# A change to a kernel

A Trainium2 kernel in raw Bass. Each change is traced through the code before it is run; then its result is given, and at the end why.

## The inputs

From the reference program:

~~~python
kernel_name = 'mk_cond_seq_d2_seqx_r8_16bda9'
~~~

The reference program's inputs, by name, type and shape:

~~~text
x: float32 [4, 256, 256]
cond_2048: float32 [4, 256]
pos_BxS: int32 [4, 256]
mask_1x1xSxS_ff0: float32 [1, 1, 256, 256]
mask_Bx1xSxS_bf1: bool [4, 1, 256, 256]
L0_cond_Wqkv: float32 [768, 256]
L0_cond_q_bias: float32 [256]
L0_cond_v_bias: float32 [256]
L0_cond_scale_mul_log: float32 [1, 16, 1, 1]
L0_cond_Wproj: float32 [256, 256]
L0_cond_bproj: float32 [256]
L0_cond_Wada: float32 [1536, 256]
L0_cond_bada: float32 [1536]
L0_cond_Wfc1: float32 [1024, 256]
L0_cond_bfc1: float32 [1024]
L0_cond_Wfc2: float32 [256, 1024]
L0_cond_bfc2: float32 [256]
L1_cond_norm_w: float32 [256, 256]
L1_cond_qkv_w: float32 [768, 256]
L1_cond_scale: float32 [4]
L1_cond_out_w: float32 [256, 256]
~~~

## The kernel

This version passes the check below. Parts that the changes do not touch are left out, as marked.

~~~python
from contextlib import ExitStack
import numpy as np
import concourse.bass as bass
from concourse import mybir
F32 = mybir.dt.float32
F32R = mybir.dt.float32r
BF16 = mybir.dt.bfloat16
I32 = mybir.dt.int32
ALU = mybir.AluOpType
ACT = mybir.ActivationFunctionType
AX = mybir.AxisListType
P = 128
B, L, C = 4, 256, 256
NT = B * L // P
TB = L // P
FC = C // P
H0, D0 = 16, C // 16
PAIRS = H0 // 2
SLOT = 64
H1, D1 = 4, C // 4
HID = 4 * C
HC = HID // P
LN_EPS = 1e-6
LOG100 = float(np.log(np.float32(100.0)))
NEG = -1e30
RING = 3
R_QK, R_V, R_PF, R_GAM, R_SML, R_SC = 0, 512, 768, 1280, 1792, 1808
R_END = 1812
ORDER = [(name, *map(int, filter(None, rest.split(".")))) for name, _, rest in (word.partition(":") for word in """
const_sel silu const_v zeros:0 stats0:0 norm0:0 ada split_wqkv0 normed0:0 head_scales split0:0 stats0:1
const_stack square0:0.0 square0:0.1 stats0:2 norm0:1 root0:0 qk0:0.0 qk0:0.1 sums0:0 normed0:1 zeros:1 split0:1
norm0:2 ada_rest stats0:3 v0:0 v0:1 unit0:0.0 unit0:0.1 normed0:2 square0:1.0 qk0:1.0 square0:1.1 root0:1
lo0:0.0 lo0:0.1 qk0:1.1 hi0:0.0 hi0:0.1 bias_count sums0:1 square0:2.0 turnk0:0.0 turnq0:0.0 turnq0:0.1 flag
split0:2 turnk0:0.1 gamma_rows max0:0.0 v0:2 max0:0.1 norm0:3 gamma:0 gamma:1 gamma:2 gamma:3 hi0:1.0
square0:2.1 hi0:1.1 unit0:1.0 unit0:1.1 max0:0.2 lo0:1.0 lo0:1.1 qk0:2.0 qk0:2.1 max0:0.3 max0:0.4 max0:0.5
turnk0:1.0 normed0:3 sums0:2 max0:0.6 max0:0.7 neg0:0 turnq0:1.0 turnq0:1.1 split0:3 shift0:0 split_wproj
turnk0:1.1 unit0:2.0 unit0:2.1 qk0:3.0 qk0:3.1 max0:1.0 score0:0.0 score0:0.1 max0:1.1 hi0:2.0 score0:0.2
max0:1.2 score0:0.3 max0:1.3 mask hi0:2.1 lo0:2.0 value0:0.0 max0:1.4 score0:0.4 score0:0.5 lo0:2.1 take0:0.0
max0:1.5 value0:0.1 max0:1.6 score0:0.6 score0:0.7 root0:2 max0:1.7 neg0:1 turnq0:2.0 out0:0.0 turnq0:2.1
shift0:1 square0:3.0 sums0:3 turnk0:2.0 turnk0:2.1 value0:0.2 value0:0.3 take0:0.1 max0:2.0 score0:1.0 max0:2.1
score0:1.1 square0:3.1 max0:2.2 score0:1.2 score0:1.3 unit0:3.0 hi0:3.0 max0:2.3 value0:1.0 max0:2.4 score0:1.4
xbias0:0 score0:1.5 unit0:3.1 hi0:3.1 max0:2.5 out0:0.1 value0:1.1 max0:2.6 take0:1.0 score0:1.6 score0:1.7
lo0:3.0 heads0:0 take0:1.1 root0:3 max0:2.7 neg0:2 heads0_lo:0 value0:1.2 value0:1.3 shift0:2 lo0:3.1 turnk0:3.0
proj0:0 turnq0:3.0 turnq0:3.1 turnk0:3.1 stats1:0 out0:1.0 out0:1.1 score0:2.0 max0:3.0 score0:2.1 max0:3.1
heads0:1 max0:3.2 score0:2.2 max0:3.3 score0:2.3 max0:3.4 score0:2.4 max0:3.5 score0:2.5 xbias1:0 xbias0:1
xbias1:1 heads0_lo:1 max0:3.6 value0:2.0 norm1:0 value0:2.1 max0:3.7 neg0:3 take0:2.0 xbias0:2 score0:2.6
split_w1 v0:3 score0:2.7 shift0:3 proj0:1 stats1:1 value0:2.2 value0:2.3 take0:2.1 score0:3.0 score0:3.1
out0:2.0 out0:2.1 score0:3.2 heads0_lo:2 score0:3.3 heads0:2 value0:3.0 value0:3.1 normed1:0 take0:3.0 norm1:1
xbias1:2 score0:3.4 score0:3.5 proj0:2 stats1:2 score0:3.6 score0:3.7 split_w2 value0:3.2 value0:3.3 split1:0
take0:3.1 out0:3.0 normed1:1 out0:3.1 split1:1 heads0_lo:3 norm1:2 fc1:0.0 xbias0:3 xbias1:3 fc1:0.1 fc1:0.2
heads0:3 fc1:0.3 gelu:0.0 gelu:0.1 gelu:0.2 gelu:0.3 fc1:1.0 fc1:1.1 proj0:3 stats1:3 split1:2 normed1:2 fc1:1.2
fc1:1.3 norm1:3 gelu:1.0 gelu:1.1 gelu:1.2 split_wqkv1 split_wout1 fc2:0 stats2:0 normed1:3 square1:0.0
square1:0.1 norm2:0 gelu:1.3 fc1:2.0 cos:0.0 fc1:2.1 cos:0.1 gelu:2.0 split1:3 fc1:2.2 gelu:2.1 split2:0 fc1:2.3
normed2:0 gelu:2.2 gelu:2.3 fc2:1 stats2:1 qk1:0.0 qk1:0.1 rsums1:0 norm2:1 fc2:2 root1:0 fc1:3.0 stats2:2
fc1:3.1 gelu:3.0 gelu:3.1 norm2:2 normed2:1 fc1:3.2 split2:1 gelu:3.2 cos:1.0 fc1:3.3 gelu:3.3 rope:0.0 v1:0
rope:0.1 normed2:2 qk1:1.0 square1:1.0 square1:1.1 split2:2 fc2:3 stats2:3 rsums1:1 turn1:0.0 max1:0.0 max1:0.1
qk1:1.1 turn1:0.1 score1:0.0 score1:0.1 norm2:3 exp1:0.0 rope:1.0 rope:1.1 diag1:0.0 v1:1 rsums1:2 qk1:2.0 v1:2
diag1:0.1 qk1:2.1 turn1:1.0 turn1:1.1 max1:1.0 normed2:3 exp1:0.1 turnp1:0.0 score1:1.0 score1:1.1 split2:3
rope:2.0 cos:1.1 turnp1:0.1 exp1:1.0 rope:2.1 qk1:3.0 qk1:3.1 diag1:1.0 max1:1.1 value1:0 turn1:2.0 rsums1:3
diag1:1.1 turn1:2.1 heads1_lo:0 exp1:1.1 root1:1 square1:2.0 square1:2.1 cos:2.0 heads1:0 turnp1:1.0 cos:2.1
score1:2.0 max1:2.0 score1:2.1 max1:2.1 turnp1:1.1 rope:3.0 rope:3.1 diag1:2.0 v1:3 exp1:2.0 value1:1 turn1:3.0
exp1:2.1 proj1:0 diag1:2.1 turn1:3.1 turnp1:2.0 turnp1:2.1 root1:2 heads1:1 heads1_lo:1 square1:3.0 max1:3.0
max1:3.1 diag1:3.0 score1:3.0 score1:3.1 square1:3.1 cos:3.0 value1:2 diag1:3.1 exp1:3.0 exp1:3.1 proj1:1
heads1_lo:2 heads1:2 turnp1:3.0 turnp1:3.1 root1:3 heads1_lo:3 proj1:2 value1:3 proj1:3 cos:3.1 heads1:3
""".split())]
FIRST_SCORE = min(i for i, step in enumerate(ORDER) if step[0] == "max0")
AFTER_SCORES = max(i for i, step in enumerate(ORDER) if step[0] == "score0") + 1
def units_of(step):
    name, b = step[0], step[1] if len(step) > 1 else None
    i = step[2] if len(step) > 2 else None
# ... lines 71 to 104 left out
        return [(("qk1", tiles[i]), "act")]
# ... lines 106 to 115 left out
    def __init__(self, order):
        self.number, self.emptied = {}, {}
        counts = {"dve": 0, "act": 0}
        for step in order:
            for key, engine in units_of(step):
                assert key not in self.number, key
                self.number[key] = len(self.number)
                counts[engine] += 1
                self.emptied[key] = (engine, counts[engine])
        self.keys = list(self.number)
def positions(order, kinds):
    out = {}
    for step in order:
        if step[0] in kinds:
            out[(kinds.index(step[0]), step[1])] = len(out)
    return out
def build(nc, x, wqkv, wproj, wada, wfc1, wfc2, wnorm, wqkv1, wout1, cols, rows, rope, bias, mask, out):
# ... lines 133 to 136 left out
    with ExitStack() as ctx:
        def sb(name, shape, dt=F32):
            return ctx.enter_context(nc.sbuf_tensor(name, shape, dt))
        def sem(name):
            return ctx.enter_context(nc.semaphore(name))
# ... lines 142 to 159 left out
        o_raw = sb("o_raw", [P, 2, 2 * L])
# ... lines 161 to 167 left out
        ident = sb("ident", [P, P])
# ... lines 169 to 171 left out
        silu = sb("silu", [P, 3, FC * B])
# ... lines 173 to 190 left out
        sums1 = sb("sums1", [P, 2, H1])
        inv1 = sb("inv1", [P, 2, H1])
        cnt = sb("cnt", [P, 1])
        flag = sb("flag", [1, 1], I32)
# ... lines 195 to 212 left out
        gelu_u = ps[:, 0:2].rearrange("p c a b n -> p (c a b n)").rearrange("p (s n) -> p s n", s=4)
        turned1 = (gam[:, :, 0:C],
                   vs[:, 0:2].rearrange("p s t h d -> p (s t) (h d)")[:, :, C:2 * C])
        weights_q = (ps[:, 2], ps[:, 3])
        weights_k = (ps[:, 0:2].rearrange("p s i k n -> p s (i k) n"),
                     stage_b[:, :].rearrange("p (k h n) -> p k h n", k=TB, h=H1))
        diag = o_raw[:, :, :].rearrange("p s (h n) -> p s h n", h=H1)
        v1 = vs[:, :, :, :, :].rearrange("p s t h d -> p s t (h d)")[:, :, :, 0:C]
        psx = ctx.enter_context(nc.psum_tensor("psx", [P, 2, 2, TB, L], F32))
        ring = ctx.enter_context(nc.psum_tensor("ring", [P, RING, 512], F32))
        pv = ctx.enter_context(nc.psum_tensor("pv", [P, 512], F32))
        s_col, s_row, s_bias, s_mask, s_rope, s_norm, s_wada, s_wada2, s_wq, s_wp, s_w1, s_w2, s_wq1, s_wo = (
            sem(f"in_{n}") for n in ("col", "row", "bias", "mask", "rope", "norm", "wada", "wada_rest", "wq", "wp",
# ... lines 226 to 230 left out
        ring_full = sem("ring_full")
# ... lines 232 to 246 left out
        nm_ready, shp_ready, shift_in = sem("negmax_ready"), sem("shift_ready"), sem("shift_in")
        s_full, exp_done = sem("scores_full"), sem("exp_done")
        pv_full, pv_taken = sem("pv_full"), sem("pv_taken")
        at_ready = sem("heads_ready")
        sq1_ready, seed1_ready, rn1_ready = sem("sq1_ready"), sem("seed1_ready"), sem("rn1_ready")
        cos_done, rope_done = sem("cos_done"), sem("rope_done")
        max1_ready, diag_ready, heads1_hi = sem("max1_ready"), sem("diag_ready"), sem("heads1_hi")
        h_hi_ready, h_lo_ready = sem("h_hi_ready"), sem("h_lo_ready")
        s_out = sem("out_stored")
        dve_step, pool_step = sem("vector_step"), sem("pool_step")
        block = ctx.enter_context(nc.Block())
        def full(key):
            return ring_full, ring_plan.number[key] + 1
        def emptied(key):
            engine, value = ring_plan.emptied[key]
            return (ring_dve if engine == "dve" else ring_act), value
        def bank(key):
            return ring[:, ring_plan.number[key] % RING, :]
        def previous_in_bank(key):
            n = ring_plan.number[key] - RING
            return ring_plan.keys[n] if n >= 0 else None
        def stepper(eng, s):
            count = [0]
            def step(ins):
                count[0] += 1
                ins.then_inc(s, 1)
                eng.wait_ge(s, count[0])
            return step
        def last_matmul_of_norm(kind, b):
            return [("v", b), ("f1", b, HC // 2 - 1), ("v1", b)][kind]
        norm_at = norm_keys
        @block.sync
        def _(sp):
            x_v = x.rearrange("(t p) c -> p t c", p=P)
            def load_x(b):
                sp.dma_start(xs[:, TB * b:TB * b + TB, :], x_v[:, TB * b:TB * b + TB, :])\
                  .then_inc(s_x[b], 16)
# ... lines 284 to 286 left out
            def load_wada(a, b_, arrived):
                sp.dma_start(wada_sb[:, :, a:b_], wada_v[:, :, a:b_]).then_inc(arrived, 16)
            load_wada(2 * C, 3 * C, s_wada)
            load_wada(4 * C, 5 * C, s_wada)
            sp.dma_start(stage_b[:, 0:FC * 3 * C].rearrange("p (f n) -> p f n", f=FC),
                         wqkv.rearrange("(f p) n -> p f n", p=P)).then_inc(s_wq, 16)
            sp.dma_start(row[:, :], rows.to_broadcast([P, R_END])).then_inc(s_row, 16)
            load_wada(3 * C, 4 * C, s_wada2)
            load_wada(5 * C, 6 * C, s_wada2)
# ... lines 296 to 302 left out
            sp.dma_start(bias_sb[:, :, :], bias.rearrange("(t p) k -> p t k", p=P)).then_inc(s_bias, 16)
            sp.dma_start(rope_sb[:, :, :, :], rope.rearrange("(t p) s d -> p t s d", p=P)).then_inc(s_rope, 16)
            sp.dma_start(mask_u8, mask.rearrange("b (t p) k -> p b t k", p=P)).then_inc(s_mask, 16)
            def shift_rows(b):
                sp.wait_ge(*emptied(("shT", b)))
                for par in range(2):
                    sp.dma_start(qstk[SLOT * par + 48:SLOT * par + 50, b % 2, :, :].bitcast(F32),
                                 shs[2 * PAIRS * par:2 * PAIRS * (par + 1), :]).then_inc(shift_in, 16)
            shift_rows(0)
            sp.wait_ge(*full(("gam_rows",)))
# ... lines 313 to 335 left out
        def _(pool):
# ... lines 337 to 346 left out
            def rstd_of(kind, b):
                pool.wait_ge(stats_ready, stat_no[(kind, b)] + 1)
                g.tensor_tensor(rstd[:, kind, b, :], ve[:, kind, b, :], half_neg[:, 0:TB], ALU.pow)\
                 .then_inc(rstd_ready, 1)
            def inverse_root(seeded, b, n):
                pool.wait_ge(seeded, b + 1)
                y, x_, t = rn[:, :, 0:n], ss[:, :, 0:n], nt[:, :, 0:n]
                for _ in range(3):
                    step(g.tensor_tensor(t, x_, y, ALU.mult))
                    step(g.tensor_tensor(t, t, y, ALU.mult))
                    step(g.tensor_scalar(t, t, -0.5, 1.5, ALU.mult, ALU.add))
                    step(g.tensor_tensor(y, y, t, ALU.mult))
            for step_ in ORDER:
# ... lines 360 to 396 left out
                if name == "xbias0":
                    tiles = slice(TB * b, TB * b + TB)
                    pool.wait_ge(*emptied(("gam", b)))
                    pool.wait_ge(xh_ready, norm_no[(0, b)] + 1)
                    if b >= 1:
                        pool.wait_ge(x2b_ready, b)
                    step(g.tensor_tensor(term, gam[:, b, 0:C], row[:, R_PF:R_PF + C], ALU.mult))
                    g.tensor_tensor(xs[:, tiles, :], xs[:, tiles, :], term.unsqueeze(1).to_broadcast([P, TB, C]),
                                    ALU.add).then_inc(xb_ready, 1)
                if name == "xbias1":
                    tiles = slice(TB * b, TB * b + TB)
                    pool.wait_ge(xb_ready, b + 1)
                    step(g.tensor_tensor(term, gam[:, b, C:2 * C], row[:, R_PF + C:R_PF + 2 * C], ALU.mult))
                    pool.wait_ge(x2_ready, b + 1)
                    g.tensor_tensor(xs[:, tiles, :], x2[:, tiles, :], term.unsqueeze(1).to_broadcast([P, TB, C]),
                                    ALU.add).then_inc(x2b_ready, 1)
                if name == "split_w1":
                    pool.wait_ge(w_hi, 3)
                    g.tensor_tensor(w1_lo, stage_a[:, 0:FC * HID].rearrange("p (f n) -> p f n", f=FC),
                                    w1_hi, ALU.subtract).then_inc(w_lo_p, 1)
                if name == "split_w2":
                    pool.wait_ge(w_hi, 4)
                    g.tensor_tensor(w2_lo, stage_b[:, :].rearrange("p (f n) -> p f n", f=HC),
                                    w2_hi, ALU.subtract).then_inc(w_lo_p, 1)
                if name == "split_wqkv1":
                    pool.wait_ge(w_hi, 5)
                    g.tensor_tensor(wqkv_lo[:, :, :], stage_a[:, 0:FC * 3 * C].rearrange("p (f n) -> p f n", f=FC),
                                    wqkv_hi[:, :, :], ALU.subtract).then_inc(w_lo_p, 1)
                if name == "split_wout1":
                    pool.wait_ge(w_hi, 6)
                    g.tensor_tensor(wo_lo[:, :, :], stage_b[:, 0:FC * C].rearrange("p (f n) -> p f n", f=FC),
                                    wo_hi[:, :, :], ALU.subtract).then_inc(w_lo_p, 1)
                if name == "square1":
                    t = TB * b + i_
                    pool.wait_ge(*emptied(("qk1", t)))
                    if t >= TB:
                        pool.wait_ge(*full(("T1", t - TB)))
                    g.tensor_tensor(qn[:, t % TB, :], qk[:, t % TB, :], qk[:, t % TB, :], ALU.mult)\
                     .then_inc(sq1_ready, 1)
                if name == "root1":
                    inverse_root(seed1_ready, b, 2 * H1)
                    g.tensor_tensor(rn[:, :, 0:2 * H1], rn[:, :, 0:2 * H1],
                                    sqs[:, :].unsqueeze(1).to_broadcast([P, TB, 2 * H1]), ALU.mult).then_inc(rn1_ready, 1)
                if name == "cos":
                    t = TB * b + i_
                    if t == 0:
                        pool.wait_ge(s_rope, 16)
                        pool.wait_ge(w_hi, 5)
                        pool.wait_ge(w_lo_p, 3)
                    pool.wait_ge(*emptied(("qk1", t)))
                    if t >= TB:
                        pool.wait_ge(rope_done, t - TB + 1)
                    g.tensor_tensor(rope_a[:, t % 2, :].rearrange("p (g d) -> p g d", d=D1 // 2),
                                    qk[:, t % TB, :].rearrange("p (g d) -> p g d", d=D1 // 2),
                                    rope_sb[:, t % TB, 0:1, :].to_broadcast([P, 4 * H1, D1 // 2]),
                                    ALU.mult).then_inc(cos_done, 1)
                if name == "head_scales":
                    pool.wait_ge(s_row, 16)
                    g.tensor_tensor(sqs[:, 0:H1], row[:, R_SC:R_SC + H1], half_pos[:, 0:H1], ALU.pow)
                    step(g.tensor_tensor(sqs[:, H1:2 * H1], row[:, R_SC:R_SC + H1], half_pos[:, 0:H1], ALU.pow))
        @block.scalar
        def _(act):
            a = nc.scalar
            def split_hi(s, amount, dst, src):
                act.wait_ge(s, amount)
                a.activation(dst, src, ACT.Copy).then_inc(w_hi, 1)
# ... lines 463 to 482 left out
            def exps(n, free):
                act.wait_ge(s_full, n + 1)
                if free:
                    act.wait_ge(pv_full, free)
                a.activation(ps[:, n % 4], psx[:, n % 2], ACT.Exp).then_inc(exp_done, 1)
            def take_heads(key, read_before):
                act.wait_ge(*full(key))
                act.wait_ge(*full(read_before))
                src = bank(key).rearrange("p (f n) -> p f n", f=FC)
                a.activation(at[:, :, :], src, ACT.Copy)
                a.activation(at_hi[:, :, :], src, ACT.Copy).then_inc(ring_act, 1)
            def take_o(b, u):
                k = 2 * b + u
                act.wait_ge(pv_full, 4 * b + 2 * u + 2)
                if k >= 2:
                    act.wait_ge(*full(("oT", (k - 2) // 2, k % 2)))
                else:
                    act.wait_ge(const_ready, 4)
                    act.wait_ge(flag_ready, 1)
                    act.wait_ge(rows_ready, 1)
                a.activation(o_raw[:, k % 2, :], pv[:, :], ACT.Copy).then_inc(pv_taken, 1)
            for step_ in ORDER:
                name, b = step_[0], step_[1] if len(step_) > 1 else None
                i_ = step_[2] if len(step_) > 2 else None
                if name == "silu":
                    act.wait_ge(s_col, 16)
                    a.activation(silu[:, 0, :], col[:, 0:FC * B], ACT.Exp, scale=-1.0).then_inc(silu_exp, 1)
                if name == "head_scales":
                    act.wait_ge(sml_min, 1)
# ... lines 512 to 585 left out
                if name == "gelu":
                    n = (HC // 2) * b + i_
                    act.wait_ge(*emptied(("f1", b, i_)))
                    if b == 0:
                        act.wait_ge(s_full, PAIRS * B)
                    if b == 1:
                        act.wait_ge(*full(("kT", NT - 1, 1)))
# ... lines 593 to 596 left out
                if name == "qk1":
                    t = TB * b + i_
                    act.wait_ge(*full(("qk1", t)))
                    if t < TB:
                        act.wait_ge(qn_ready, NT)
                    else:
                        act.wait_ge(cos_done, t - TB + 1)
                        act.wait_ge(rope_done, t - TB + 1)
                    a.activation(qk[:, t % TB, :], bank(("qk1", t)), ACT.Copy).then_inc(ring_act, 1)
                if name == "v1":
                    act.wait_ge(*full(("v1", b)))
                    if b >= 3:
                        act.wait_ge(pv_full, 4 * B + b - 2)
                    a.activation(v1[:, b % 3, :, :], bank(("v1", b)).rearrange("p (t n) -> p t n", t=TB), ACT.Copy)\
                     .then_inc(ring_act, 1)
                if name == "turn1":
                    t = TB * b + i_
                    act.wait_ge(*full(("T1", t)))
                    if i_ == 0:
                        if b == 0:
                            act.wait_ge(x2_ready, B)
                        if b >= 2:
                            act.wait_ge(s_full, PAIRS * B + 2 * (b - 1))
                    a.activation(turned1[b % 2][:, :, i_ * P:i_ * P + P], bank(("T1", t)).rearrange("p (c n) -> p c n", c=4),
                                 ACT.Copy).then_inc(ring_act, 1)
                if name == "exp1":
                    m = 2 * b + i_
                    act.wait_ge(max1_ready, m + 1)
                    if m >= 2:
                        act.wait_ge(*full(("P1", (m - 2) // 2, m % 2, 1)))
                        act.wait_ge(diag_ready, m - 1)
                    n = PAIRS * B + m
                    for i in range(2):
                        for f in range(FC):
                            ins = a.activation(weights_q[m % 2][:, i, f, :], psx[:, n % 2, i, f, :], ACT.Exp,
                                               bias=nm1[:, m % 2, 2 * i + f:2 * i + f + 1],
                                               accum_out=sums1[:, m % 2, 2 * i + f:2 * i + f + 1])
                    ins.then_inc(exp_done, 1)
                if name == "turnp1":
                    key = ("P1", b, i_, 0)
# ... lines 637 to 645 left out
                if name == "heads1":
                    act.wait_ge(pv_full, 4 * B + b + 1)
                    act.wait_ge(*full(("pj", B - 1) if b == 0 else ("po", b - 1)))
                    a.activation(at_hi[:, :, :], pv[:, :].rearrange("p (f n) -> p f n", f=FC), ACT.Copy)\
                     .then_inc(heads1_hi, 1)
        @block.tensor
        def _(pe):
            mm = nc.tensor.matmul
            def claim(key):
                before = previous_in_bank(key)
                if before is not None:
                    pe.wait_ge(*emptied(before))
                return bank(key)
            def three(dst, lhs, rhs, start, stop):
                mm(dst, lhs[0], rhs[0], start=start, stop=False)
                mm(dst, lhs[0], rhs[1], start=False, stop=False)
                return mm(dst, lhs[1], rhs[0], start=False, stop=stop)
            def transposes(dst, sources, idt=None):
                for i, src in enumerate(sources):
                    last = nc.tensor.transpose(dst[:, i * P:(i + 1) * P], src, ident[:, :])
                return last
            def adaptive(dst, chunks):
                for j in chunks:
                    for f in range(FC):
                        last = mm(dst[:, B * j:B * j + B], wada_sb[:, f, 2 * C + j * P:2 * C + (j + 1) * P],
                                  silu[:, 2, f * B:(f + 1) * B], start=(f == 0), stop=(f == FC - 1))
                return last
            def norm_transposed(kind, b):
                key = ("xT", kind, b)
                dst = claim(key)
                pe.wait_ge(xh_ready, norm_no[(kind, b)] + 1)
                transposes(dst, [xh[:, t, f * P:(f + 1) * P] for f in range(FC) for t in range(TB)])\
                    .then_inc(ring_full, 1)
            def operand(kind, b, f, tok):
                s = norm_no[(kind, b)] % 2
                return xm_hi[:, s, f, tok], xm_lo[:, s, f, tok]
            def qk_products(kind, b, i, key):
                pe.wait_ge(xm_ready, norm_no[(kind, b)] + 1)
                dst = claim(key)
                for f in range(FC):
                    last = three(dst, operand(kind, b, f, slice(i * P, i * P + P)),
                                 (wqkv_hi[:, f, 0:2 * C], wqkv_lo[:, f, 0:2 * C]), f == 0, f == FC - 1)
                last.then_inc(ring_full, 1)
            def v_products(kind, b, key):
                dst = claim(key)
                pe.wait_ge(xm_ready, norm_no[(kind, b)] + 1)
                for i in range(TB):
                    tok = slice(i * P, i * P + P)
                    for f in range(FC):
                        last = three(dst[:, i * C:(i + 1) * C], operand(kind, b, f, tok),
                                     (wqkv_hi[:, f, 2 * C:3 * C], wqkv_lo[:, f, 2 * C:3 * C]), f == 0, f == FC - 1)
                last.then_inc(ring_full, 1)
            def max_scores(b, qc, p, with_bias):
                key = ("mx", b, qc, p)
                dst = claim(key)
                if (qc, p) == (0, 0):
                    for w in ("qT", "kT"):
                        pe.wait_ge(*emptied((w, TB * b + 1, 1)))
                last = mm(dst, qstk[:, b % 2, p, qc * P:(qc + 1) * P], kstk[:, b % 2, 2 * p:2 * p + 2, :],
                          start=True, stop=not with_bias)
                if with_bias:
                    for i in range(2):
                        last = mm(dst[:, i * L:(i + 1) * L], ident[:, :], bias_sb[:, qc, :], start=False, stop=(i == 1))
                last.then_inc(ring_full, 1)
            def shift_transposed(b):
                dst = claim(("shT", b))
                pe.wait_ge(shp_ready, b + 1)
                for qc in range(TB):
                    last = nc.tensor.transpose(dst[0:4 * PAIRS, qc * P:(qc + 1) * P],
                                               shp[:, qc, :, :, :].rearrange("p a j h -> p (a j h)"), ident[:, :])
                last.then_inc(ring_full, 1)
# ... lines 717 to 747 left out
            def output_token_major(b, u):
                key = ("oT", b, u)
                dst = claim(key)
                pe.wait_ge(pv_taken, 2 * b + u + 1)
                k = 2 * b + u
                transposes(dst, [o_raw[:, k % 2, i * P:(i + 1) * P] for i in range(4)]).then_inc(ring_full, 1)
            def heads_transposed(b, key, source):
                dst = claim(key)
                pe.wait_ge(*emptied(source))
                transposes(dst, [o_tok[:, t, f * P:(f + 1) * P] for f in range(FC) for t in range(TB)])\
                    .then_inc(ring_full, 1)
            def project(key, n, w):
                dst = claim(key)
                pe.wait_ge(at_ready, n + 1)
                for i in range(TB):
                    tok = slice(i * P, i * P + P)
                    for f in range(FC):
                        last = three(dst[:, i * C:(i + 1) * C], (at_hi[:, f, tok], at_lo[:, f, tok]),
                                     (w[0][:, f, :], w[1][:, f, :]), f == 0, f == FC - 1)
                last.then_inc(ring_full, 1)
            def walk(steps, with_bias):
                for step_ in steps:
# ... lines 770 to 846 left out
                    if name == "fc1":
# ... lines 848 to 852 left out
                        for i in range(2):
                            c = slice((2 * i_ + i) * P, (2 * i_ + i + 1) * P)
                            for f in range(FC):
                                last = three(dst[:, i * L:(i + 1) * L], (w1_hi[:, f, c], w1_lo[:, f, c]),
                                             operand(1, b, f, slice(0, L)), f == 0, f == FC - 1)
                        last.then_inc(ring_full, 1)
                    if name == "fc2":
                        if b == 0:
# ... lines 861 to 863 left out
                        for i in range(TB):
                            tok = slice(i * P, i * P + P)
                            for c in range(HC):
                                last = three(dst[:, i * C:(i + 1) * C], (h_hi[b % 2][:, c, tok], h_lo[b % 2][:, c, tok]),
                                             (w2_hi[:, c, :], w2_lo[:, c, :]), c == 0, c == HC - 1)
                        last.then_inc(ring_full, 1)
                    if name == "qk1":
                        if b == 0 and i_ == 0:
# ... lines 872 to 875 left out
                    if name == "turn1":
                        t = TB * b + i_
                        dst = claim(("T1", t))
                        pe.wait_ge(rope_done, t + 1)
                        transposes(dst, [qn[:, t % TB, c * P:(c + 1) * P] for c in range(4)]).then_inc(ring_full, 1)
                    if name == "score1":
                        n = PAIRS * B + 2 * b + i_
                        pe.wait_ge(exp_done, n - 1)
                        pe.wait_ge(*emptied(("T1", TB * b + 1)))
                        pe.wait_ge(mask_ready, 1)
# ... lines 886 to 891 left out
                                dims = slice(D1 * i, D1 * i + D1)
                                last = mm(dst[:, i, f, :], turned1[b % 2][dims, f, i_ * P:i_ * P + P],
                                          turned1[b % 2][dims, 2 + f, :], start=False, stop=(f == FC - 1))
                        last.then_inc(s_full, 1)
                    if name == "turnp1":
                        m = 2 * b + i_
                        pe.wait_ge(exp_done, PAIRS * B + m + 1)
                        pe.wait_ge(diag_ready, m + 1)
                        for kc in range(TB):
                            dst = claim(("P1", b, i_, kc))
                            for h in range(H1):
                                last = mm(dst[:, h * P:(h + 1) * P], weights_q[m % 2][:, h % 2, h // 2, kc * P:(kc + 1) * P],
                                          diag[:, m % 2, h, :], start=True, stop=True)
                            last.then_inc(ring_full, 1)
                    if name == "value1":
                        pe.wait_ge(*emptied(("v1", b)))
                        pe.wait_ge(pv_taken, 2 * B)
                        if b >= 1:
                            pe.wait_ge(at_ready, B + b)
                        for kc in range(TB):
                            pe.wait_ge(*emptied(("P1", b, TB - 1, kc)))
                        for f in range(FC):
                            for kc in range(TB):
# ... lines 915 to 924 left out
            walk(ORDER[:FIRST_SCORE], False)
            pe.wait_ge(*emptied(("flag",)))
            bias_flag = nc.tensor.value_load(flag[0:1, 0:1], min_val=0, max_val=1 << 20)
            with nc.tensor.If(bias_flag == 0):
# ... lines 929 to 933 left out
        def _(dve):
# ... lines 935 to 950 left out
            def split_lo(n, hi, lo, src):
                dve.wait_ge(w_hi, n)
                v.tensor_tensor(lo[:, :, :], src.rearrange("p (f n) -> p f n", f=FC), hi[:, :, :], ALU.subtract)\
                 .then_inc(w_lo_d, 1)
            def seed(b, n, least, seeded):
                y, x_, t = rn[:, :, 0:n], ss[:, :, 0:n], nt[:, :, 0:n]
                step(least)
                step(v.tensor_scalar(t.bitcast(I32), x_.bitcast(I32), 1, None, ALU.logical_shift_right))
                v.tensor_scalar(y.bitcast(I32), t.bitcast(I32), -1.0, float(0x5f3759df), ALU.mult, ALU.add)\
                 .then_inc(seeded, 1)
            def statistics(kind, b, src):
                for i in range(TB):
                    step(v.bn_stats(bnst[:, kind, b, i, :], src[:, TB * b + i, :]))
                for i in range(TB):
                    step(v.bn_aggr(mv[:, kind, b, i, :], bnst[:, kind, b, i, :]))
                if kind < 2:
                    v.tensor_scalar(ve[:, kind, b, :], mv[:, kind, b, :, 1], LN_EPS, None, ALU.add).then_inc(stats_ready, 1)
                else:
                    step(v.tensor_tensor(ve[:, kind, b, :], mv[:, kind, b, :, 0], mv[:, kind, b, :, 0], ALU.mult))
                    v.scalar_tensor_tensor(ve[:, kind, b, :], ve[:, kind, b, :], LN_EPS, mv[:, kind, b, :, 1],
                                           ALU.add, ALU.add).then_inc(stats_ready, 1)
            def normalise(kind, b, src):
                n = norm_no[(kind, b)]
                dve.wait_ge(rstd_ready, stat_no[(kind, b)] + 1)
                if n >= 1:
                    dve.wait_ge(*full(("xT",) + norm_at[n - 1]))
                for i in range(TB):
                    mean = mv[:, kind, b, i, 0:1] if kind < 2 else zero_col[:, :]
                    ins = v.tensor_scalar(xh[:, i, :], src[:, TB * b + i, :], mean, rstd[:, kind, b, i:i + 1],
                                          ALU.subtract, ALU.mult)
                ins.then_inc(xh_ready, 1)
            def split_norm(kind, b):
                n = norm_no[(kind, b)]
                dve.wait_ge(*emptied(("xT", kind, b)))
                if n >= 2:
                    dve.wait_ge(*full(last_matmul_of_norm(*norm_at[n - 2])))
                step(v.tensor_copy(xm_hi[:, n % 2], xmt[:, :, :]))
                v.tensor_tensor(xm_lo[:, n % 2], xmt[:, :, :], xm_hi[:, n % 2], ALU.subtract).then_inc(xm_ready, 1)
            def row_max(b, qc, p):
                key = ("mx", b, qc, p)
                if b >= 1 and (qc, p) == (0, 0):
                    dve.wait_ge(shp_ready, b)
                dve.wait_ge(*full(key))
                v.tensor_reduce(nm[:, qc, :, p], bank(key).rearrange("p (h n) -> p h n", h=2), AX.X, ALU.max,
                                negate=True).then_inc(ring_dve, 1)
# ... lines 996 to 1013 left out
            def negative_max(m):
                dve.wait_ge(*emptied(("mx", m, TB - 1, PAIRS - 1)))
                if m >= 1:
                    dve.wait_ge(*full(("shT", m - 1)))
                step(v.tensor_copy(shp[:, :, :, 0, :].bitcast(F32R), nm[:, :, :, :]))
                v.tensor_tensor(shp[:, :, :, 1, :].bitcast(F32R), nm[:, :, :, :], shp[:, :, :, 0, :], ALU.subtract)\
                 .then_inc(shp_ready, 1)
            def shift_rows(m):
                dve.wait_ge(*full(("shT", m)))
                if m >= 1:
                    dve.wait_ge(shift_in, 32 * m)
                v.tensor_copy(shs, bank(("shT", m))[0:4 * PAIRS, 0:L]).then_inc(ring_dve, 1)
            def split_heads(key):
                dve.wait_ge(*emptied(key))
                v.tensor_tensor(at_lo[:, :, :], at[:, :, :], at_hi[:, :, :], ALU.subtract)\
                 .then_inc(at_ready, 1)
            for step_ in ORDER:
# ... lines 1031 to 1061 left out
                    v.tensor_copy(flag[:, :], bank(("flag",))[0:1, 0:1]).then_inc(ring_dve, 1)
# ... lines 1063 to 1179 left out
                if name == "rope":
# ... lines 1181 to 1183 left out
                    if t == 0:
                        dve.wait_ge(s_rope, 16)
                        dve.wait_ge(w_lo_p, 3)
                        dve.wait_ge(w_hi, 5)
                    dve.wait_ge(*emptied(("qk1", t)))
                    step(v.tensor_tensor(bb, x_, rope_sb[:, t % TB, 1:2, :].to_broadcast([P, 4 * H1, D1 // 2]), ALU.mult))
                    dve.wait_ge(cos_done, t + 1)
# ... lines 1191 to 1199 left out
                if name == "max1":
                    m = 2 * b + i_
                    dve.wait_ge(s_full, PAIRS * B + m + 1)
                    if m >= 2:
                        dve.wait_ge(exp_done, PAIRS * B + m - 1)
                    v.tensor_reduce(nm1[:, m % 2, :], psx[:, m % 2].rearrange("p i f n -> p (i f) n"), AX.X, ALU.max,
                                    negate=True).then_inc(max1_ready, 1)
                if name == "diag1":
                    m = 2 * b + i_
                    dve.wait_ge(exp_done, PAIRS * B + m + 1)
                    step(v.reciprocal(inv1[:, m % 2, :], sums1[:, m % 2, :]))
                    if m >= 2:
                        dve.wait_ge(*full(("P1", (m - 2) // 2, m % 2, 1)))
                    elif m == 0:
                        dve.wait_ge(*full(("oT", B - 1, 1)))
                    v.tensor_tensor(diag[:, m % 2].rearrange("p (f i) n -> p f i n", i=2),
                                    ident[:, :].unsqueeze(1).unsqueeze(1).to_broadcast([P, FC, 2, P]),
                                    inv1[:, m % 2, :].rearrange("p (i f) -> p f i", i=2).unsqueeze(3)
                                    .to_broadcast([P, FC, 2, P]), ALU.mult).then_inc(diag_ready, 1)
                if name == "turnp1":
                    key = ("P1", b, i_, 1)
                    dve.wait_ge(*full(key))
                    if b >= 2:
                        dve.wait_ge(pv_full, 4 * B + b - 1)
                    elif b == 1:
# ... lines 1225 to 1229 left out
                if name == "heads1_lo":
                    dve.wait_ge(heads1_hi, b + 1)
                    v.tensor_tensor(at_lo[:, :, :], pv[:, :].rearrange("p (f n) -> p f n", f=FC), at_hi[:, :, :], ALU.subtract)\
                     .then_inc(at_ready, 1)
# ... lines 1234 to 1238 left out
_INS = ["x", "wqkv", "wproj", "wada", "wfc1", "wfc2", "wnorm", "wqkv1", "wout1", "cols", "rows", "rope", "bias", "mask"]
def kernel(x, cond_2048, pos_BxS, mask_1x1xSxS_ff0, mask_Bx1xSxS_bf1, L0_cond_Wqkv, L0_cond_q_bias, L0_cond_v_bias,
# ... lines 1241 to 1244 left out
    def arr(a):
        return np.asarray(a)
    def columns(a, n):
        return arr(a).reshape(n, P).T
# ... lines 1249 to 1257 left out
    rope = np.stack([np.cos(theta), np.sin(theta)], axis=1).astype(np.float32)
# ... lines 1259 to 1267 left out
    for name in _INS:
        a = np.ascontiguousarray(given[name])
        arrays[f"in_{name}"] = a
        args.append(nc.dram_tensor(f"in_{name}", a.shape, mybir.dt.from_np(a.dtype), kind="ExternalInput").ap())
    out = nc.dram_tensor("out_0", (B * L, C), F32, kind="ExternalOutput").ap()
# ... lines 1273 to 1276 left out
~~~

## The check

Each version is built for the chip and then run in the instruction-level simulator with its race detector on. The run must end, and the outputs must be finite and agree with the reference within bounds. A version can fail by a data race, a semaphore race, a deadlock, NaN or inf, wrong values, a read of memory that it has not written, or a refusal by the build. The simulator fills memory that was never written with NaN and refuses most reads of bytes that still belong to an earlier tile. The race detector takes semaphore waits and drains, with what follows from them, as order. Queue order serves between TensorE's matmuls and transposes, except in the row-tile case below; on another engine it does not order a compute instruction's write after an earlier compute instruction's read, whatever the distance. It also counts as data races, when nothing orders them, two engines on one PSUM bank and 32-partition quadrant, reads included; two matmuls from different row tiles of one tiling mode into one bank and quadrant; and two Pool instructions in which different Q7 cores both read or both write the same 16 partitions, the cores being counted from each operand's start partition. A wait on an engine's compute instruction covers its earlier compute instructions. Most reads of SBUF or PSUM bytes last written under another tensor's name are refused, padding included.

## Change 1, to the kernel above

~~~diff
--- before.py
+++ after.py
@@ -216,7 +216,7 @@
         weights_q = (ps[:, 2], ps[:, 3])
         weights_k = (ps[:, 0:2].rearrange("p s i k n -> p s (i k) n"),
                      stage_b[:, :].rearrange("p (k h n) -> p k h n", k=TB, h=H1))
-        diag = o_raw[:, :, :].rearrange("p s (h n) -> p s h n", h=H1)
+        weights_h = [w.rearrange("p i f n -> p (i f) n") for w in weights_q]
         v1 = vs[:, :, :, :, :].rearrange("p s t h d -> p s t (h d)")[:, :, :, 0:C]
         psx = ctx.enter_context(nc.psum_tensor("psx", [P, 2, 2, TB, L], F32))
         ring = ctx.enter_context(nc.psum_tensor("ring", [P, RING, 512], F32))
@@ -250,7 +250,8 @@
         at_ready = sem("heads_ready")
         sq1_ready, seed1_ready, rn1_ready = sem("sq1_ready"), sem("seed1_ready"), sem("rn1_ready")
         cos_done, rope_done = sem("cos_done"), sem("rope_done")
-        max1_ready, diag_ready, heads1_hi = sem("max1_ready"), sem("diag_ready"), sem("heads1_hi")
+        max1_ready, heads1_hi = sem("max1_ready"), sem("heads1_hi")
+        inv1_ready, even_scaled, odd_scaled = sem("inv1_ready"), sem("weights_scaled_pool"), sem("odd_weights_scaled_vector")
         h_hi_ready, h_lo_ready = sem("h_hi_ready"), sem("h_lo_ready")
         s_out = sem("out_stored")
         dve_step, pool_step = sem("vector_step"), sem("pool_step")
@@ -450,6 +451,13 @@
                                     qk[:, t % TB, :].rearrange("p (g d) -> p g d", d=D1 // 2),
                                     rope_sb[:, t % TB, 0:1, :].to_broadcast([P, 4 * H1, D1 // 2]),
                                     ALU.mult).then_inc(cos_done, 1)
+                if name == "diag1":
+                    m = 2 * b + i_
+                    heads = 2 if b == B - 1 else H1
+                    pool.wait_ge(inv1_ready, m + 1)
+                    w = weights_h[m % 2][:, 0:heads, :]
+                    g.tensor_tensor(w, w, inv1[:, m % 2, 0:heads].unsqueeze(2).to_broadcast([P, heads, L]), ALU.mult)\
+                     .then_inc(even_scaled, 1)
                 if name == "head_scales":
                     pool.wait_ge(s_row, 16)
                     g.tensor_tensor(sqs[:, 0:H1], row[:, R_SC:R_SC + H1], half_pos[:, 0:H1], ALU.pow)
@@ -624,7 +632,7 @@
                     act.wait_ge(max1_ready, m + 1)
                     if m >= 2:
                         act.wait_ge(*full(("P1", (m - 2) // 2, m % 2, 1)))
-                        act.wait_ge(diag_ready, m - 1)
+                        act.wait_ge(inv1_ready, m - 1)
                     n = PAIRS * B + m
                     for i in range(2):
                         for f in range(FC):
@@ -895,14 +903,13 @@
                         last.then_inc(s_full, 1)
                     if name == "turnp1":
                         m = 2 * b + i_
-                        pe.wait_ge(exp_done, PAIRS * B + m + 1)
-                        pe.wait_ge(diag_ready, m + 1)
+                        pe.wait_ge(even_scaled, m + 1)
+                        if b == B - 1:
+                            pe.wait_ge(odd_scaled, i_ + 1)
                         for kc in range(TB):
                             dst = claim(("P1", b, i_, kc))
-                            for h in range(H1):
-                                last = mm(dst[:, h * P:(h + 1) * P], weights_q[m % 2][:, h % 2, h // 2, kc * P:(kc + 1) * P],
-                                          diag[:, m % 2, h, :], start=True, stop=True)
-                            last.then_inc(ring_full, 1)
+                            transposes(dst, [weights_q[m % 2][:, h % 2, h // 2, kc * P:(kc + 1) * P] for h in range(H1)])\
+                                .then_inc(ring_full, 1)
                     if name == "value1":
                         pe.wait_ge(*emptied(("v1", b)))
                         pe.wait_ge(pv_taken, 2 * B)
@@ -1207,15 +1214,14 @@
                 if name == "diag1":
                     m = 2 * b + i_
                     dve.wait_ge(exp_done, PAIRS * B + m + 1)
-                    step(v.reciprocal(inv1[:, m % 2, :], sums1[:, m % 2, :]))
                     if m >= 2:
-                        dve.wait_ge(*full(("P1", (m - 2) // 2, m % 2, 1)))
-                    elif m == 0:
-                        dve.wait_ge(*full(("oT", B - 1, 1)))
-                    v.tensor_tensor(diag[:, m % 2].rearrange("p (f i) n -> p f i n", i=2),
-                                    ident[:, :].unsqueeze(1).unsqueeze(1).to_broadcast([P, FC, 2, P]),
-                                    inv1[:, m % 2, :].rearrange("p (i f) -> p f i", i=2).unsqueeze(3)
-                                    .to_broadcast([P, FC, 2, P]), ALU.mult).then_inc(diag_ready, 1)
+                        dve.wait_ge(even_scaled, m - 1)
+                    v.reciprocal(inv1[:, m % 2, :], sums1[:, m % 2, :]).then_inc(inv1_ready, 1)
+                    if b == B - 1:
+                        dve.wait_ge(inv1_ready, m + 1)
+                        w = weights_h[m % 2][:, 2:H1, :]
+                        v.tensor_tensor(w, w, inv1[:, m % 2, 2:H1].unsqueeze(2).to_broadcast([P, 2, L]), ALU.mult)\
+                         .then_inc(odd_scaled, 1)
                 if name == "turnp1":
                     key = ("P1", b, i_, 1)
                     dve.wait_ge(*full(key))
~~~

### Trace

1. Hunks in diff order.
- Views: `diag` over `o_raw` goes. `weights_h` flattens `ps[:, 2]` and `ps[:, 3]` to [P, 4, L].
- Semaphores: `diag_ready` goes. `inv1_ready`, `even_scaled` and `odd_scaled` arrive.
- Pool: a new `diag1` branch scales the weights in place by `inv1`, 4 heads, or 2 when b is 3.
- ScalarE `exp1`: the wait moves from `diag_ready` to `inv1_ready`, same value m-1.
- TensorE `turnp1`: the waits become `even_scaled` (and `odd_scaled` for b=3). Four matmuls against `diag` become four transposes into the same ring bank.
- VectorE `diag1`: reciprocal only, with increment `inv1_ready`. The waits on `full(P1 ...)` and `full(oT, 3, 1)` go, and a wait on `even_scaled` comes. For b=3 it also scales two heads.

2. View indices. `weights_h` merges (i f), so row 2*i+f. `exp1` writes `weights_q[m % 2][:, i, f, :]` with `accum_out=sums1[:, m % 2, 2 * i + f:...]`. Scale and row match. The PE source `[:, h % 2, h // 2]` for h=0..3 reads rows 0, 2, 1, 3, the same sources as the old product, so each head goes to the same columns of the bank.

3. Arithmetic of the transpose. The old product was W.T @ (I * inv), which scales by the query's inverse in the output column. The new one scales row q of W first and transposes. That is the same value up to rounding. The ring bank is F32 and the transposes use `ident`, as other callers do. The declaration of `ps` is left out; the old matmul paired it with the F32 `diag`.

4. Data order of the weights. Pool waits `inv1_ready >= m+1`. The reciprocal that increments it waits `exp_done >= PAIRS*B+m+1`, raised by the last of four ACTIVATEs. So Pool's in-place write follows ScalarE's writes. TensorE waits `even_scaled >= m+1`, so its reads follow Pool's write, and the removed `exp_done` wait is implied. For b=3, `odd_scaled` takes the values 1 and 2 for i_=0 and 1. Pool takes rows 0:2 and VectorE rows 2:4, which are disjoint.

5. Reuse of the slots. Does reciprocal m overwrite `inv1[:, m % 2]` under Pool's read for m-2? `dve.wait_ge(even_scaled, m - 1)` covers Pool's m-2. VectorE reads `inv1` itself only at m=6 and 7, after which nothing rewrites it. `sums1` slot: exp m waits `inv1_ready >= m-1`, which is reciprocal m-2. Weights slot: exp m waits the second `P1` bank of m-2, whose transposes followed the scaling. No race appears here.

6. Removed waits. `full(oT, 3, 1)` protected `o_raw` from `diag`'s write, which no longer exists. `full(P1, ...)` protected the old `diag` slot, also gone. The `o_raw` bytes now have one printed writer, `take_o`.

7. Semaphores. `inv1_ready` and `odd_scaled` rise only on VectorE, `even_scaled` only on Pool, each in its engine's order, so no wait can be met by rival increments.

8. Operand legality on Pool: the weights and `inv1` are SBUF tensors (ScalarE writes `ps` from the PSUM tensor `psx`), and all start at partition 0. A GpSimd `tensor_tensor` is ordinary there.

9. Now the place of the added instruction in Pool's stream. Pool previously did nothing at `diag1`. It now blocks at each one. The question is what Pool must still deliver that VectorE needs before its own `diag1`. The relevant part of ORDER, with both engines walking `for step_ in ORDER`:
`... cos:1.0 fc1:3.3 gelu:3.3 rope:0.0 v1:0 rope:0.1 ... norm2:3 exp1:0.0 rope:1.0 rope:1.1 diag1:0.0 v1:1 rsums1:2 qk1:2.0 v1:2 diag1:0.1 ... rope:2.0 cos:1.1 turnp1:0.1`.

10. Pool's share in that range: `cos:1.0`, `square1:1.0`, `square1:1.1`, `stats2:3`, then `diag1:0.0` (new), `diag1:0.1` (new), `cos:1.1`. The `cos` increments before `diag1:0.0` are `cos:0.0`, `cos:0.1` and `cos:1.0`, so `cos_done` is 3 when Pool reaches it. The fourth, `cos:1.1` (t=3), comes after both new branches.

11. VectorE's share: `rope:1.0`, `rope:1.1`, then `diag1:0.0`. `rope` does `dve.wait_ge(cos_done, t + 1)`. The line that sets t is in the omitted lines 1181 to 1183. But the printed uses `rope_sb[:, t % TB, ...]`, `emptied(("qk1", t))` and TensorE's `pe.wait_ge(rope_done, t + 1)` with t = TB*b+i_ fix it as the tile number. For `rope:1.1`, t = 3, and the wait is `cos_done >= 4`.

12. Follow the cycle. VectorE at `rope:1.1` needs `cos_done` = 4, which only Pool's `cos:1.1` gives. Pool is stopped before it at `diag1:0.0` by `pool.wait_ge(inv1_ready, m + 1)` with m=0, value 1. `inv1_ready` becomes 1 only at VectorE's reciprocal in `diag1:0.0`, which lies after `rope:1.1` in VectorE's stream. Neither can advance.

13. Could something let one side past? A wait holds its engine's later instructions; streams are walked in order, and `cos_done` has one printed incrementer. In the earlier version Pool ran on to `cos:1.1`, whose waits are `emptied(("qk1", 3))` and `rope_done >= 2`. Both are reachable, as `rope:0.0` and `rope:0.1` precede `rope:1.1`. So the old ORDER worked because Pool was free there, and the change does not touch ORDER.

14. Does an earlier fault pre-empt this? Before the first `diag1`, nothing differs in any stream, and no changed instruction executes before the stall. The first changed branch that is reached is Pool's wait itself. TensorE's `turnp1:0.0`, which waits `even_scaled >= 1`, can then never run, either.

15. Weighing: the data ordering, reuse and arithmetic of the new scheme hold on the printed lines. The stall between `rope:1.1` on VectorE and `diag1:0.0` on Pool does not depend on timing and is met before any other changed work. The forecast is a deadlock.

Verdict before the run: it deadlocks (chance of passing: 3 in 100).

### Result

The version deadlocked.

~~~text
DeadlockException: Deadlock detected!
simulate(): machine quiescent with 11 timeline(s) still parked — deadlock:
  Core 0: PL waits for DVE, DVE waits for PL.
  The program has branches, so an instruction said to be still to come may never run.
  Core 0: PL is stuck at I-395 (TensorTensor, kernel.py:459): inv1_ready (Sem167) is 0 and must be >= 1. DVE I-4951 (Reciprocal, kernel.py:1219) would add 1, but comes 7 instructions after I-4940, where DVE is stuck; 7 more instructions would add to it.
  Core 0: DVE is stuck at I-4940 (TensorTensor, kernel.py:1205): rn1_ready (Sem162) is 1 and must be >= 2. PL I-430 (TensorTensor, kernel.py:439) would add 1, but comes 18 instructions after I-395, where PL is stuck; 2 more instructions would add to it.
  Core 0: SP is stuck at I-94 (DMACopy, kernel.py:334): ring_emptied_by_vector (Sem122) is 100 and must be >= 105. DVE I-4972 (TensorCopy, kernel.py:1234) would add 1, but comes 20 instructions after I-4940, where DVE is stuck; 11 more instructions would add t
~~~

## Trying a fix

Steps 9 to 13 of the trace have the right pair of engines, but the message shows a wider cycle. PL is stuck in `diag1:0.0` on `inv1_ready` 0, needing 1. DVE is stuck in `rope:1.0` on `rn1_ready` 1, needing 2, which Pool's `root1:1` gives; ORDER places that after `diag1:1.1`. The Pool wait of the new `diag1` branch set it off. The same slip recurs: `rope:1.1` needs `cos:1.1`; `rsums1:2`, before `diag1:0.1`, likely needs `square1:2.0` and `square1:2.1`; ropes 2 need `root1:2` and `cos:2` before `diag1:1.0`; `rsums1:3` and ropes 3 repeat the pattern before `diag1:1.1` and `diag1:2.0`. One repair is to put all this Pool work ahead of the matching `diag1`. Moving only `root1`, `square1` and `cos` words keeps the DVE order and ring numbers. The message is cut in its SP line.

~~~diff
--- before.py
+++ after.py
@@ -55,12 +55,14 @@
 fc1:3.1 gelu:3.0 gelu:3.1 norm2:2 normed2:1 fc1:3.2 split2:1 gelu:3.2 cos:1.0 fc1:3.3 gelu:3.3 rope:0.0 v1:0
 rope:0.1 normed2:2 qk1:1.0 square1:1.0 square1:1.1 split2:2 fc2:3 stats2:3 rsums1:1 turn1:0.0 max1:0.0 max1:0.1
-qk1:1.1 turn1:0.1 score1:0.0 score1:0.1 norm2:3 exp1:0.0 rope:1.0 rope:1.1 diag1:0.0 v1:1 rsums1:2 qk1:2.0 v1:2
+qk1:1.1 turn1:0.1 score1:0.0 score1:0.1 norm2:3 exp1:0.0 cos:1.1 root1:1 rope:1.0 rope:1.1 diag1:0.0 v1:1
+square1:2.0 square1:2.1 rsums1:2 qk1:2.0 v1:2
 diag1:0.1 qk1:2.1 turn1:1.0 turn1:1.1 max1:1.0 normed2:3 exp1:0.1 turnp1:0.0 score1:1.0 score1:1.1 split2:3
-rope:2.0 cos:1.1 turnp1:0.1 exp1:1.0 rope:2.1 qk1:3.0 qk1:3.1 diag1:1.0 max1:1.1 value1:0 turn1:2.0 rsums1:3
-diag1:1.1 turn1:2.1 heads1_lo:0 exp1:1.1 root1:1 square1:2.0 square1:2.1 cos:2.0 heads1:0 turnp1:1.0 cos:2.1
+cos:2.0 cos:2.1 root1:2 rope:2.0 turnp1:0.1 exp1:1.0 rope:2.1 qk1:3.0 qk1:3.1 diag1:1.0 max1:1.1 value1:0
+turn1:2.0 square1:3.0 square1:3.1 rsums1:3
+diag1:1.1 turn1:2.1 heads1_lo:0 exp1:1.1 cos:3.0 root1:3 cos:3.1 heads1:0 turnp1:1.0
 score1:2.0 max1:2.0 score1:2.1 max1:2.1 turnp1:1.1 rope:3.0 rope:3.1 diag1:2.0 v1:3 exp1:2.0 value1:1 turn1:3.0
-exp1:2.1 proj1:0 diag1:2.1 turn1:3.1 turnp1:2.0 turnp1:2.1 root1:2 heads1:1 heads1_lo:1 square1:3.0 max1:3.0
-max1:3.1 diag1:3.0 score1:3.0 score1:3.1 square1:3.1 cos:3.0 value1:2 diag1:3.1 exp1:3.0 exp1:3.1 proj1:1
-heads1_lo:2 heads1:2 turnp1:3.0 turnp1:3.1 root1:3 heads1_lo:3 proj1:2 value1:3 proj1:3 cos:3.1 heads1:3
+exp1:2.1 proj1:0 diag1:2.1 turn1:3.1 turnp1:2.0 turnp1:2.1 heads1:1 heads1_lo:1 max1:3.0
+max1:3.1 diag1:3.0 score1:3.0 score1:3.1 value1:2 diag1:3.1 exp1:3.0 exp1:3.1 proj1:1
+heads1_lo:2 heads1:2 turnp1:3.0 turnp1:3.1 heads1_lo:3 proj1:2 value1:3 proj1:3 heads1:3
 """.split())]
 FIRST_SCORE = min(i for i, step in enumerate(ORDER) if step[0] == "max0")
~~~

Apart from the inserted `diag1` branches, Pool keeps its old relative order, so the old orderings by semaphore stay. Each `diag1` on Pool now follows everything that VectorE needs before its own reciprocal, and none of the moved work needs a later scaling. The risks are a use of the moved words in a left-out line, or a race in the in-place scaling that the deadlock hid. The printed waits argue against the second, so a pass is likely. Chance of passing: 85 in 100.

The patched version passed the check.

The run confirms that the reordered Pool words end the deadlock and that the in-place scaling passes the check; it was not run on a chip. The patch cures the fault and keeps every hunk of the change. That "DVE is stuck in `rope:1.0`" is inferred: the line in the message falls among the left-out lines after the `cos_done` wait of `rope`, and `rope:1.1` would have stopped at that wait first. The needs of `rsums1` rest on left-out lines and are a guess. No run tested the `square1` and later moves alone.

## Why change 1 failed

Each compute engine walks `ORDER` in its own stream, and a wait holds everything behind it; the code and the message both show this. Before the change Pool had no `diag1` work, so it ran on to `root1:1` however late that word stood. The Trainium skill's page on debugging hangs lists unsatisfiable semaphore waits as a hang cause, so a chip would hang too (not run).

The trace in hindsight. Steps 9 to 13 decided it: Pool blocks at `diag1:0.0` ahead of work that VectorE needs before its own `diag1:0.0`. The semaphore named was not the one met.

Step 12 is right that `rope:1.1` needs `cos_done` = 4, but it is false in placing the stalled VectorE there: VectorE stopped earlier on `rn1_ready`, likely in `rope:1.0`. Step 10 listed Pool's share of the range and did not ask about `root1:1`, which stood after it. Step 15, "The stall between `rope:1.1` on VectorE and `diag1:0.0` on Pool", repeats the false place. The `cos_done` cycle is also real by the printed `ORDER`, but it lies later and was not reached; the patched version lacks it, with `cos:1.1` before `diag1:0.0`.

Step 11 rested on left-out lines for t, and the `rn1_ready` wait was left out too. The result confirms that Pool's added wait stops the run.

To carry over. When work moves to another engine under an existing step of a shared order, list every increment that engine makes later in the order, and check that the producer of the new wait needs none of them first, directly or through another engine.
